# A change to a kernel

A Trainium2 kernel in raw Bass. Each change is traced through the code before it is run; then its result is given, and at the end why.

## The inputs

From the reference program:

~~~python
kernel_name = 'mk_recurrent_d1_jaxref_r8_1110f9'
~~~

The reference program's inputs, by name, type and shape:

~~~text
L0_attn_hidden_states: float32 [4, 512, 256]
L0_attn_qkv_w: float32 [3072, 256]
L0_attn_g_w: float32 [2048, 256]
L0_attn_b_w: float32 [16, 256]
L0_attn_gk_w: float32 [16, 256]
L0_attn_conv_w: float32 [3072, 4]
L0_attn_out_norm_w: float32 [128]
L0_attn_o_w: float32 [256, 2048]
L0_ffn_w1: float32 [704, 256]
L0_ffn_w2: float32 [704, 256]
L0_ffn_w3: float32 [256, 704]
~~~

## The kernel

This version passes the check below. Parts that the changes do not touch are left out, as marked.

~~~python
from contextlib import ExitStack
import concourse.bass as bass
from concourse import mybir
F32 = mybir.dt.float32
BF16 = mybir.dt.bfloat16
I32 = mybir.dt.int32
ALU = mybir.AluOpType
ACT = mybir.ActivationFunctionType
AX = mybir.AxisListType
P = 128
NB = 4
HG = 4
NC = 4
SEQ = NC * P
NG = 4
NI = NB * NG
D = 256
KD = D // P
F = 704
FM = 6
# ... lines 21 to 26 stand in the diff
C_CAU, C_IND, C_THREE = 834, 962, 1474
C_END = C_THREE + P
class Count:
    def __init__(self, sem, per, step=1, start=0):
        self.sem, self.per, self.step, self.start = sem, per, step, start
    def after(self, n, k):
        return (n * self.per + k) * self.step + self.start
def wait(eng, count, n, k):
# ... lines 35 to 59 stand in the diff
        for s in CORE:
            if s[0] == "L":
                yield s, c, 0
            elif s[0] == "R":
                yield (s, c - 1, 0) if c else (s, NC - 1, -1)
# ... lines 65 to 71 stand in the diff
        for name, j, shift in STEPS:
            n = k + shift
            if name in stages and not (isinstance(n, int) and not 0 <= n < NI):
                stages[name](n, (parity + shift) % 2, j)
    body(-1, 1)
    body(0, 0)
    with eng.Fori(0, (NI - 2) // 2) as i:
        body(2 * i + 1, 1)
        body(2 * i + 2, 0)
    body(NI - 1, 1)
    body(NI, 0)
RSQRT_STEPS = 3 + 3 * NEWTON
def rsqrt_steps(dve, sem, done, x, h, y, t):
    dve.wait_ge(sem, done)
    dve.tensor_scalar(h, x, -0.5, None, ALU.mult).then_inc(sem, 1)
    dve.tensor_scalar(y.bitcast(I32), x.bitcast(I32), 1, None, ALU.arith_shift_right).then_inc(sem, 1)
    dve.wait_ge(sem, done + 2)
    dve.tensor_scalar(y.bitcast(I32), y.bitcast(I32), -1.0, RSQRT_SEED, ALU.mult, ALU.add).then_inc(sem, 1)
    for i in range(NEWTON):
        dve.wait_ge(sem, done + 3 + 3 * i)
        dve.tensor_tensor(t, y, y, ALU.mult).then_inc(sem, 1)
        dve.wait_ge(sem, done + 4 + 3 * i)
        dve.tensor_tensor(t, t, h, ALU.mult).then_inc(sem, 1)
        dve.wait_ge(sem, done + 5 + 3 * i)
        dve.scalar_tensor_tensor(y, t, 1.5, y, ALU.add, ALU.mult).then_inc(sem, 1)
def attention_kernel(nc, x, wa, cw, bgk, wo, onw, w1t, w2t, w3t, cst, rows, diag, tri_d, out):
    ctx = ExitStack()
    with ctx:
        def sb(name, shape, dt=F32):
            return ctx.enter_context(nc.sbuf_tensor(name, shape, dt))
        def two(name, cols, dt=F32):
            return [sb(f"{name}{j}", [P, cols], dt) for j in range(2)]
        xnT = sb("xnT", [P, KD, NB * SEQ])
        acc = sb("acc", [P, NB * NC * D])
        cs = sb("cs", [P, C_ALL])
# ... lines 107 to 110 left out
        GX = sb("GX", [P, NC, HG * P], BF16)
        eG, eGC, wK = sb("eG", [P, NI * 16]), sb("eGC", [P, NI * 16]), sb("wK", [P, NI * 16])
# ... lines 113 to 137 stand in the diff
            return ctx.enter_context(nc.semaphore(name))
        def heads(t, c=None):
            a = t[:, :] if c is None else t[:, c * SEQ:(c + 1) * SEQ]
            return a.rearrange("p (h t) -> p h t", h=HG)
        def halves(t, c, odd, w):
            a = t[:, c * SEQ:(c + 1) * SEQ] if not isinstance(t, bass.AP) else t
            return a.rearrange("p (g a u) -> p g a u", a=2, u=w)[:, :, odd, :]
        def each(v, n=P):
            return v.unsqueeze(2).to_broadcast([P, v.shape[1], n])
        ident = cs[:, C_ID:C_ID + P]
# ... lines 148 to 156 left out
        with nc.Block() as block:
# ... lines 158 to 175 left out
            @block.gpsimd
            def _(pool):
# ... lines 178 to 187 stand in the diff
                    pool.tensor_copy(cau[:, c * P:(c + 1) * P], c0[:, C_CAU - C_ALL:C_CAU - C_ALL + P]).then_inc(s_init, 1)
                pool.tensor_copy(one3[:, :], c0[:, C_THREE - C_ALL:C_THREE - C_ALL + P]).then_inc(s_init, 1)
# ... lines 190 to 249 left out
            def _(act):
# ... lines 251 to 257 left out
                act.wait_ge(s_cum, 1)
                act.activation(eG[:, :], banks[1][:, 0:256], ACT.Exp).then_inc(s_eg, 1)
# ... lines 260 to 265 stand in the diff
                for q in range(8):
                    kk, tq = q // 4, q % 4
# ... lines 268 to 281 left out
                pe.wait_ge(s_g, 10)
                for q, src in enumerate((Gs, Gs, Hs, Hs)):
# ... lines 284 to 296 stand in the diff
        def wait_bank(pe, name, n):
            j, m = RING_AT[name] - BANKS, n
            while True:
                if j < 0:
                    j, m = j + len(RING), m - 1
                    if isinstance(m, int) and m < 0:
                        return
                use = RING[j]
                here = use is not None
# ... lines 306 to 312 stand in the diff
            @block.tensor
            def _(pe):
                def project(n, p, t):
                    name = f"P{t}" if t < 6 else f"G{t - 6}"
                    if t in (0, 2, 6):
# ... lines 318 to 338 stand in the diff
                        wait(pe, C[ready], n, k)
                        wait_bank(pe, name, n)
                        t = src[p] if isinstance(src, list) else src
                        for c in range(NC):
                            mm = pe.transpose(bank(name)[:, c * P:(c + 1) * P], t[:, c * P:(c + 1) * P], ident)
                        mm.then_inc(C[done].sem, 1)
# ... lines 345 to 353 stand in the diff
                    wait(pe, C["sq"], n, 2 + c)
                    if c == 0:
# ... lines 356 to 359 left out
                    mm.then_inc(C["sqp"].sem, 1)
# ... lines 361 to 380 left out
                    mm.then_inc(C["otp"].sem, 1)
# ... lines 382 to 389 left out
                def half(t, c, odd, w):
                    a = halves(t, c or 0, odd, w)
                    n = a.shape[1] // HG
                    return [a[:, h * n:(h + 1) * n, :] for h in range(HG)]
                def pair(b, h, o):
# ... lines 395 to 436 stand in the diff
                    if c == 0:
# ... lines 438 to 440 left out
                    pe.matmul(bO[:, :], KT[p][:, c * P:(c + 1) * P], S[:, :], start=True, stop=True).then_inc(C["ks"].sem, 1)
                def rb(n, p, c):
                    if c:
                        wait(pe, C["rr"], n, c)
                    else:
                        wait(pe, C["vn"], n, 1)
# ... lines 447 to 454 stand in the diff
                    wait(pe, C["pt"], n, c + 1)
                    if c:
                        wait(pe, C["qt"], n, c)
                    else:
                        wait(pe, C["oe"], n, 0)
                    for h in range(HG):
# ... lines 461 to 467 stand in the diff
                        return
                    wait(pe, C["kh"], n, c + 1)
# ... lines 470 to 482 stand in the diff
            def _(act):
                def conv_start(n, p, t):
                    if t == 0:
# ... lines 486 to 493 stand in the diff
                    if t < 2:
                        wait(act, C["gate"], n - 1, HG)
                    act.activation(th[t % 2][:, :], cacc[t % 2][:, :], ACT.Tanh, scale=0.5).then_inc(C["th"].sem, 1)
                def gate_tanh(n, p, h):
                    wait(act, C["proj"], n, 7 + h)
                    if h < 2:
                        wait(act, C["silu"], n, 6)
                    else:
# ... lines 502 to 521 stand in the diff
                    act.activation(PT[p][:, c * SEQ:(c + 1) * SEQ], bank(f"E{c}")[:, :], ACT.Exp).then_inc(C["e"].sem, 1)
# ... lines 523 to 526 left out
                    act.activation(gr[:, :], bank(f"QR{c}")[:, :], ACT.Exp).then_inc(C["eq"].sem, 1)
                def lc(n, p, c):
                    wait(act, C["x32"], n, c + 1)
                    act.mul(halves(X32, 0, 0, 32), bX[:, 0:256].rearrange("p (g u) -> p g u", u=32), -1.0).then_inc(C["xe32"].sem, 1)
                def le(n, p, c):
                    wait(act, C["x64"], n, c + 1)
# ... lines 533 to 549 stand in the diff
                    last.then_inc(C["fs"].sem, 1)
                bodies(act, dict(P=conv_start, H=silu_tanh, G=gate_tanh, GS=gram_scaled, TK=k_rows, TV=v_rows, E=decay,
                                  QR=row_decay, OT=scale_out, Lc=lc, Le=le, Lf=lf, Rb=rb, Rc=rc))
# ... lines 553 to 560 stand in the diff
                        dve.scalar_tensor_tensor(a[:, d:SEQ], b[:, 0:SEQ - d], cwt[:, t, 3 - d:4 - d], a[:, d:SEQ],
                                                 ALU.mult, ALU.add).then_inc(C["conv"].sem, 1)
# ... lines 563 to 576 left out
                    dve.scalar_tensor_tensor(dst, a, 1.0, b, ALU.add, ALU.mult).then_inc(C["silu"].sem, 1)
                def gate(n, p, h):
                    wait(dve, C["th"], n, 7 + h)
                    wait(dve, C["ot"], n - 2, 4)
# ... lines 581 to 615 stand in the diff
                    t = PT[p][:, c * SEQ:(c + 1) * SEQ]
                    dve.scalar_tensor_tensor(t, bank(f"QK{c}")[:, :], rk[p][:, c:c + 1], t,
                                             ALU.mult, ALU.mult).then_inc(C["pt"].sem, 1)
                def la(n, p, c):
                    wait(dve, C["x16"], n, c + 1)
                    neg = cs[:, C_NEG:C_NEG + 64].unsqueeze(1).to_broadcast([P, HG, 64])
                    dve.tensor_tensor(halves(Xf, 0, 0, 16).rearrange("p (h m) u -> p h m u", h=HG),
                                      bX[:, 0:256].rearrange("p (h m u) -> p h m u", h=HG, m=4),
# ... lines 624 to 648 stand in the diff
                    if c < NC - 1:
                        wait(dve, C["su"], n, c + 1)
                        if c == 0:
                            dve.tensor_copy(S[:, :], bS[:, :]).then_inc(C["s"].sem, 1)
                        else:
                            wait(dve, C["s"], n, c)
                            for h in range(HG):
                                j = 4 * c + h
                                s = S[:, h * P:(h + 1) * P]
                                last = dve.scalar_tensor_tensor(s, s, dec[p][:, j:j + 1], bS[:, h * P:(h + 1) * P],
                                                                ALU.mult, ALU.add)
                            last.then_inc(C["s"].sem, 1)
# ... lines 661 to 677 stand in the diff
                    sg = SG[p][:, :].rearrange("p (h t) -> p h t", h=HG)[:, :, c * P:(c + 1) * P]
                    dve.scalar_tensor_tensor(heads(OT[c % 2]), bank(f"OT{c}")[:, :].rearrange("p (h t) -> p h t", h=HG),
                                             wv[:, 0:1], sg, ALU.mult, ALU.mult).then_inc(C["ot"].sem, 1)
                def add_out(n, p, c):
# ... lines 682 to 689 stand in the diff
                    if t:
# ... lines 691 to 693 left out
                    pool.tensor_tensor(sqr[:, :], KT[p][:, :], KT[p][:, :], ALU.mult).then_inc(C["sq"].sem, 1)
# ... lines 695 to 699 left out
                    pool.tensor_tensor(sqr[:, :], q, q, ALU.mult).then_inc(C["sq"].sem, 1)
# ... lines 701 to 711 left out
                def invert_blocks(n, p, _):
# ... lines 713 to 731 left out
                    for a, src in ((0, blkU[:, :, :].rearrange("p r t -> p t r")), (1, blkU[:, :, :])):
                        for half, mcol in ((0, C_EVEN), (1, C_ODD)):
                            last = pool.tensor_tensor(blkO[:, a, :, 16 * half:16 * half + 16], src,
# ... lines 735 to 751 stand in the diff
                    pool.tensor_tensor(heads(Kh[c % 2]), k, each(wk[p][:, 4 * c:4 * c + 4]), ALU.mult).then_inc(C["kh"].sem, 1)
                def square_o(n, p, c):
                    wait(pool, C["oe"], n, c + 1)
# ... lines 755 to 767 stand in the diff
                def row_parts(n):
                    wait(sp, C["ep"], n - 1, 4)
                    wait(sp, C["qrp"], n - 1, 3)
                    i = n % NI
                    for a in range(3):
                        g = rows[bass.ds(i * 16, 16), a, :].rearrange("(o r) t -> o r t", o=1)
                        sp.dma_start(GX[a:a + 1].rearrange("p c (h t) -> p (c h) t", h=HG), g).then_inc(C["rowl"].sem, 16)
                        h = rows[bass.ds(256 + i * 16, 16), a, :].rearrange("(c h) t -> h c t", h=HG)
                        sp.dma_start(HX[3 + 4 * a:7 + 4 * a], h).then_inc(C["rowl"].sem, 16)
                def out_weights(n):
                    wait(sp, C["outp"], n - 1, 4)
                    sp.dma_start(wot[:], wo[bass.ds(n % NG, 1)].rearrange("a p h d -> (a p) h d")).then_inc(C["wol"].sem, 16)
                def blocks_out(n, p):
                    wait(sp, C["bp"], n, 4)
                    for b in range(8):
                        src = BP[p][16 * b:16 * b + 16, :].rearrange("p (u t) -> p u t", t=P)[:, :, 16 * b:16 * b + 16]
                        dst = diag.rearrange("(u b) r t -> b r u t", b=8)[b]
                        sp.dma_start(dst, src).then_inc(C["dgw"].sem, 16)
# ... lines 786 to 821 stand in the diff
                with sp.Fori(0, (NI - 2) // 2) as i:
                    body(2 * i + 1, 1)
                    out_weights(2 * i + 1)
# ... lines 825 to 838 stand in the diff
        tg = [Kh[j][:, 0:D] for j in range(2)]
        ug = [OT[j][:, 0:D] for j in range(2)]
# ... lines 841 to 890 left out
                def split(b):
                    at = bass.ds(b * SEQ, SEQ)
                    r = xnT[:, :, at]
                    for j in range(3):
                        if j:
                            dve.wait_ge(f_lo, b * 5 + 2 * j)
                        dve.tensor_copy(parts[j][:, :, at], r).then_inc(f_lo, 1)
                        if j < 2:
                            dve.wait_ge(f_lo, b * 5 + 2 * j + 1)
                            dve.tensor_tensor(r, r, parts[j][:, :, at], ALU.subtract).then_inc(f_lo, 1)
# ... lines 901 to 979 left out
def kernel(**inputs):
# ... lines 981 to 992 left out
        "wa": tiles.reshape(NG, NT, P, KD, P).transpose(0, 4, 1, 3, 2),
# ... lines 994 to 1002 left out
    args = {k[3:]: nc.dram_tensor(k, v.shape, mb.dt.from_np(v.dtype), kind="ExternalInput").ap() for k, v in arrays.items()}
    args["rows"] = nc.dram_tensor("rows", (4 * P, 3, P), BF16, kind="Internal").ap()
    args["diag"] = nc.dram_tensor("diag", (P, 16, 16), F32, kind="Internal").ap()
    args["tri_d"] = nc.dram_tensor("tri_d", (P, 2, 16, 32), F32, kind="Internal").ap()
# ... lines 1007 to 1010 left out
~~~

## The check

Each version is built for the chip and then run in the instruction-level simulator with its race detector on. The run must end, and the outputs must be finite and agree with the reference within bounds. A version can fail by a data race, a semaphore race, a deadlock, NaN or inf, wrong values, a read of memory that it has not written, or a refusal by the build. The simulator fills memory that was never written with NaN and refuses most reads of bytes that still belong to an earlier tile.

## Change 1, to the kernel above

~~~diff
--- before.py
+++ after.py
@@ -21,6 +21,7 @@
 FR = F - (FM - 1) * P
 NT = 2 * HG + 2
 RSQRT_SEED = float(0x5F3759DF)
+OUT_EPS = 1e-5
 NEWTON = 3
 C_ID, C_TRI, C_STR, C_ONES, C_EYE, C_NEG, C_EVEN, C_ODD = 0, 128, 256, 384, 512, 768, 832, 833
 C_ALL = 834
@@ -35,25 +36,31 @@
     v = count.after(n, k)
     if not isinstance(v, int) or v > count.start:
         eng.wait_ge(count.sem, v)
-RING = [
-    ("P0", "conv", 3, 0), ("P1", "conv", 6, 0), ("SK", "nk", 1, 0), ("GR", "gh", 1, 0), ("TV", "vn", 1, 0),
-    ("TK", "kn", 1, 0), ("GT", "gr", 1, 0), ("E0", "e", 1, 0), ("E1", "e", 2, 0), ("E2", "e", 3, 0),
-    ("E3", "e", 4, 0), ("P2", "conv", 9, 0), ("P3", "conv", 12, 0), ("OT0", "ot", 1, 1), ("P4", "conv", 15, 0),
-    ("OUT0", "acc", 1, 1), ("P5", "conv", 18, 0), ("OT1", "ot", 2, 1), ("SQ0", "nq", 1, 0), ("OUT1", "acc", 2, 1),
-    ("QK0", "pt", 1, 0), ("QK1", "pt", 2, 0), ("OT2", "ot", 3, 1), ("QK2", "pt", 3, 0), ("OUT2", "acc", 3, 1),
-    ("QK3", "pt", 4, 0), ("OT3", "ot", 4, 1), ("QR1", "eq", 1, 0), ("QR2", "eq", 2, 0), ("OUT3", "acc", 4, 1),
-    ("QR3", "eq", 3, 0), ("G0", "gate", 1, 0), ("G1", "gate", 2, 0), ("G2", "gate", 3, 0), ("G3", "gate", 4, 0),
-    None,
-]
-RING_AT = {u[0]: j for j, u in enumerate(RING) if u}
-BANKS = 3
 CORE = "La . Ra . Lb . Lc . Rb . Ld . Le . Rc . Lf .".split()
 FILL = [
-    ["P0", "P1", "H0", "H1 SK", "GR", "TV", "TK GS", "GT E0", "E1"],
-    ["FN E2", "E3", "P2", "P3 H2", "OT0 H3", "P4", "OUT0 H4", "P5", "OT1 H5"],
-    ["SQ0 SQ1", "OUT1", "SQ2 SQ3", "QK0", "QK1", "OT2 IV", "QK2", "OUT2", "QK3"],
-    ["OT3", "QR1 QR2", "OUT3", "QR3", "G0", "G1", "G2", "G3", ""],
+    ["P0", "P1", "", "C0", "H0 GR", "C1 SK", "H1 TV", "GS P2", "TK GT"],
+    ["FN E0", "E1", "P3", "C2 E2", "H2 E3", "C3 OT0", "H3", "OUT0", "OT1 P4"],
+    ["OUT1", "P5", "IV", "C4", "H4 OT2", "C5", "H5 OUT2 OT3", "SQ0 OUT3", "SQ1 G0"],
+    ["SQ2", "SQ3 QK0", "QK1", "QK2 QR1", "QR2 G1", "QK3 QR3", "G2", "G3", ""],
 ]
+BACK = ("FN", "OT", "OUT")
+FREED = {"P": ("raw", 6), "SK0": ("nk", 1), "GR0": ("gh", 1), "TV0": ("vn", 1), "TK0": ("kn", 1), "GT0": ("gr", 1),
+         "E": ("e", 4), "OT": ("ot", 4), "OUT": ("acc", 4), "SQ0": ("nq", 1), "QK": ("pt", 4), "QR": ("eq", 3),
+         "G": ("gate", 4)}
+BANKS = 3
+def ring():
+    uses = []
+    for stage in " ".join(" ".join(f) for f in FILL).split():
+        name = stage.rstrip("0123456789")
+        j = int(stage[len(name):] or 0)
+        if name in FREED:
+            uses.append((stage, FREED[name][0], j if name == "QR" else j + 1, name in BACK))
+        elif f"{name}{j}" in FREED:
+            uses.append((f"{name}{j}", FREED[f"{name}{j}"][0], 1, False))
+    return uses + [None] * (-len(uses) % BANKS)
+RING = ring()
+RING_AT = {u[0]: j for j, u in enumerate(RING) if u}
+assert not any(u[3] for u in RING[-BANKS:] if u)
 def steps():
     for c in range(NC):
         gaps = iter(FILL[c])
@@ -65,7 +72,7 @@
             else:
                 for f in next(gaps).split():
                     name = f.rstrip("0123456789")
-                    yield name, int(f[len(name):] or 0), -1 if name in ("FN", "OT", "OUT") else 1
+                    yield name, int(f[len(name):] or 0), -1 if name in BACK else 1
 STEPS = list(steps())
 def bodies(eng, stages):
     def body(k, parity):
@@ -113,25 +120,27 @@
         wv = sb("wv", [P, 1])
         KT, Kn, Vn = two("KT", SEQ), two("Kn", SEQ), two("Vn", SEQ)
         QT, SG, BP, PT = two("QT", 4 * SEQ), two("SG", 4 * SEQ), two("BP", 4 * SEQ), two("PT", 4 * SEQ)
-        rk, cq, so = two("rk", NC), two("cq", 16), two("so", 16)
+        rk, eq2, so = two("rk", NC), two("eq2", 16), two("so", 16)
         wk, sR, dec = two("wk", 16), two("sR", 16), two("dec", 16)
-        T16, U16, OB = sb("T16", [P, 4 * SEQ]), sb("U16", [P, 4 * SEQ]), sb("OB", [P, 4 * SEQ])
-        wt = sb("wt", [P, NT, KD, P])
+        T, U = sb("T", [P, 4 * SEQ]), two("U", 4 * SEQ)
+        OB = sb("OB", [P, 4 * SEQ])
+        wt = sb("wt", [P, 6, KD, P])
         wot = sb("wot", [P, HG, D])
         cwt = sb("cwt", [P, 6, 4])
-        cacc, th = two("cacc", SEQ), two("th", SEQ)
+        xr, cacc, th = two("xr", SEQ), two("cacc", SEQ), two("th", SEQ)
         sqr = sb("sqr", [P, SEQ])
         VT = sb("VT", [P, SEQ])
         gr = sb("gr", [P, SEQ])
         gsb = VT
         Xf, X32, X64 = sb("Xf", [P, SEQ]), sb("X32", [P, SEQ]), sb("X64", [P, HG * 64])
-        T32, U32 = sb("T32", [P, SEQ]), two("U32", SEQ)
-        Rb, Yb, S, o2 = sb("Rb", [P, SEQ]), sb("Yb", [P, SEQ]), sb("S", [P, SEQ]), sb("o2", [P, SEQ])
+        RY = sb("RY", [P, SEQ])
+        S, o2 = sb("S", [P, SEQ]), sb("o2", [P, SEQ])
         Kh, OT = two("Kh", SEQ), two("OT", SEQ)
         blkB, blkU, blkt = sb("blkB", [P, 16, 16]), sb("blkU", [P, 16, 16]), sb("blkt", [P, 64])
         blkO = sb("blkO", [P, 2, 16, 32])
         newton = [sb(f"newton{j}", [P, 16]) for j in range(4)]
-        fo = sb("fo", [P, 16])
+        kx, fx, fo = sb("kx", [P, NC]), sb("fx", [P, 16]), sb("fo", [P, 16])
+        nhalf = sb("nhalf", [P, 16])
         banks = [ctx.enter_context(nc.psum_tensor(f"bank{j}", [P, 512], F32)) for j in range(8)]
         bX, bZ, bO, bY, bS = banks[3:8]
         def sem(name):
@@ -178,10 +187,11 @@
                 for t in (Xf, X32, X64, HX, GX):
                     pool.memset(t[:], 0.0).then_inc(s_init, 1)
                 pool.memset(acc[:, :], 0.0).then_inc(s_init, 1)
-                for t in (T16, U16):
+                for t in (T, *U):
                     pool.memset(t[:, :], 0.0).then_inc(s_init, 1)
+                pool.memset(nhalf[:, :], -0.5).then_inc(s_init, 1)
                 pool.wait_ge(s_c, 32)
-                pool.wait_ge(s_init, 8)
+                pool.wait_ge(s_init, 10)
                 for c in range(NC):
                     pool.tensor_copy(GX[:, c, :], c0[:, C_IND - C_ALL:C_IND - C_ALL + 512]).then_inc(s_init, 1)
                     pool.tensor_copy(HX[:, c, :], c0[:, C_THREE - C_ALL:C_THREE - C_ALL + P]).then_inc(s_init, 1)
@@ -260,6 +270,8 @@
                 act.activation(eGC[:, :], banks[1][:, 256:512], ACT.Exp).then_inc(s_eg, 1)
                 act.wait_ge(s_w, 1)
                 act.activation(wK[:, :], Ws, ACT.Exp).then_inc(s_eg, 1)
+                act.wait_ge(s_eg, 1)
+                act.mul(eG[:, :], eG[:, :], -1.0).then_inc(s_eg, 1)
             @block.tensor
             def _(pe):
                 pe.wait_ge(s_c, 32)
@@ -284,13 +296,13 @@
                     mm = pe.transpose(banks[2][:, q * P:(q + 1) * P], src[:, (q % 2) * P:(q % 2 + 1) * P], ident)
                 mm.then_inc(s_rt, 1)
         C = {name: Count(sem(name), per) for name, per in dict(
-            proj=NT, acc_=6, conv=18, th=6 + HG, silu=6, sq=5, stat=1, sqp=4, nk=RSQRT_STEPS + 4, nq=RSQRT_STEPS + 2,
+            proj=NT, raw=6, conv=18, th=6 + HG, silu=6, sq=5, stat=1, sqp=4, nk=1, kn_=1, ks_=3, nq=1,
             tkp=1, kn=1, tvp=1, vn=1, grp=1, gh=1, gtp=1, gr=1, ep=4, e=4, bp=4, qkp=4, pt=4, qrp=3, eq=3, qt=3,
-            gate=4, sub=33, x16=4, xm=4, z16=4, u32=4, cp=4, x32=4, xe32=4, z32=4, u64=4, x64=4, xe64=4, z64=4, uf=4,
-            ks=3, rr=3, y=4, ye=4, o=4, oe=4, su=3, s=3, kh=3, o2=4, sr=4, nf=RSQRT_STEPS + 4, fs=4, otp=4, ot=4,
+            gate=4, sub=33, x16=4, xm=4, z16=4, u32=4, x32=4, xe32=4, z32=4, u64=4, x64=4, xe64=4, z64=4, uf=4,
+            ks=3, rr=3, y=4, ye=4, o=4, oe=4, su=3, s=3, kh=3, o2=4, sr=4, fx=1, nf=1, clr=3, tclr=4, fs=4, otp=4, ot=4,
             outp=4, acc=4).items()}
         C["outp"].start = 1
-        for name, per in dict(wkv=1, wq=1, wg=1, cl=1, wol=1, rowl=6, dgw=8, dgr=1, tuw=2, tur=16).items():
+        for name, per in dict(wkv=1, wq=1, wg=1, cl=1, wol=1, rowl=6, dgw=8, dgr=1, tuw=2, tr=8, ur=8).items():
             C[name] = Count(sem(name + "_dma"), per, 16)
         def bank(name):
             return banks[RING_AT[name] % BANKS]
@@ -306,7 +318,7 @@
                 if here and isinstance(m, int):
                     here = 2 <= m < NI + 2 if use[3] else m < NI
                 if here:
-                    wait(pe, C[use[1]], m - 2 * use[3], use[2])
+                    wait(pe, C[use[1]], m - 2 if use[3] else m, use[2])
                     return
                 j -= BANKS
         with nc.Block() as block:
@@ -318,21 +330,21 @@
                         wait(pe, C[{0: "wkv", 2: "wq", 6: "wg"}[t]], n, 1)
                     wait_bank(pe, name, n)
                     for kk in range(KD):
-                        mm = pe.matmul(bank(name)[:, :], wt[:, t, kk, :], xnT[:, kk, bass.ds((n // NG) * SEQ, SEQ)],
+                        mm = pe.matmul(bank(name)[:, :], wt[:, t if t < 6 else t - 4, kk, :], xnT[:, kk, bass.ds((n // NG) * SEQ, SEQ)],
                                        start=(kk == 0), stop=(kk == KD - 1))
                     mm.then_inc(C["proj"].sem, 1)
                 def gram(n, p, _):
                     wait(pe, C["silu"], n, 1)
-                    wait_bank(pe, "GR", n)
+                    wait_bank(pe, "GR0", n)
                     for c in range(NC):
                         kc = KT[p][:, c * P:(c + 1) * P]
-                        mm = pe.matmul(bank("GR")[:, c * P:(c + 1) * P], kc, kc, start=True, stop=True)
+                        mm = pe.matmul(bank("GR0")[:, c * P:(c + 1) * P], kc, kc, start=True, stop=True)
                     mm.then_inc(C["grp"].sem, 1)
                 def gram_t(n, p, _):
                     wait(pe, C["gh"], n, 1)
-                    wait_bank(pe, "GT", n)
+                    wait_bank(pe, "GT0", n)
                     for c in range(NC):
-                        mm = pe.transpose(bank("GT")[:, c * P:(c + 1) * P], gsb[:, c * P:(c + 1) * P], ident)
+                        mm = pe.transpose(bank("GT0")[:, c * P:(c + 1) * P], gsb[:, c * P:(c + 1) * P], ident)
                     mm.then_inc(C["gtp"].sem, 1)
                 def rows_of(src, ready, k, name, done):
                     def go(n, p, _):
@@ -345,9 +357,9 @@
                     return go
                 def stats_k(n, p, _):
                     wait(pe, C["sq"], n, 1)
-                    wait_bank(pe, "SK", n)
+                    wait_bank(pe, "SK0", n)
                     for c in range(NC):
-                        mm = pe.matmul(bank("SK")[:, c:c + 1], sqr[:, c * P:(c + 1) * P], cs[:, C_ONES:C_ONES + 1],
+                        mm = pe.matmul(bank("SK0")[:, c:c + 1], sqr[:, c * P:(c + 1) * P], cs[:, C_ONES:C_ONES + 1],
                                        start=True, stop=True)
                     mm.then_inc(C["stat"].sem, 1)
                 def stats_q(n, p, c):
@@ -395,42 +407,43 @@
                     return b[:, o + 64 * h:o + 64 * h + 64]
                 def la(n, p, c):
                     if c == 0:
-                        wait(pe, C["tur"], n, 16)
+                        wait(pe, C["ur"], n, 8)
+                        wait(pe, C["tr"], n, 8)
+                        wait(pe, C["clr"], n - 2, 3)
+                        wait(pe, C["tclr"], n - 1, 4)
                     wait(pe, C["xe64"], n, c)
                     for h in range(HG):
-                        mm = pe.matmul(pair(bX, h, 0), heads(BP[p], c)[:, h, :], half(T16, c, 0, 16)[h], start=True, stop=True)
+                        mm = pe.matmul(pair(bX, h, 0), heads(BP[p], c)[:, h, :], half(T, c, 0, 16)[h], start=True, stop=True)
                     mm.then_inc(C["x16"].sem, 1)
                 def lb_(n, p, c):
                     wait(pe, C["xm"], n, c + 1)
                     wait(pe, C["uf"], n, c)
                     for h in range(HG):
-                        pe.matmul(pair(bZ, h, 0), heads(U16, c)[:, h, :], half(Xf, None, 0, 16)[h], start=True, stop=True)
-                        mm = pe.matmul(pair(bZ, h, 256), heads(Xf)[:, h, :], half(U16, c, 1, 16)[h], start=True, stop=True)
+                        pe.matmul(pair(bZ, h, 0), heads(U[p], c)[:, h, :], half(Xf, None, 0, 16)[h], start=True, stop=True)
+                        mm = pe.matmul(pair(bZ, h, 256), heads(Xf)[:, h, :], half(U[p], c, 1, 16)[h], start=True, stop=True)
                     mm.then_inc(C["z16"].sem, 1)
                 def lc(n, p, c):
                     wait(pe, C["u32"], n, c + 1)
-                    wait(pe, C["cp"], n, c + 1)
-                    for h in range(HG):
-                        mm = pe.matmul(pair(bX, h, 0), heads(BP[p], c)[:, h, :], half(T32, None, 0, 32)[h], start=True, stop=True)
+                    for h in range(HG):
+                        mm = pe.matmul(pair(bX, h, 0), heads(BP[p], c)[:, h, :], half(T, c, 0, 32)[h], start=True, stop=True)
                     mm.then_inc(C["x32"].sem, 1)
                 def ld(n, p, c):
                     wait(pe, C["xe32"], n, c + 1)
-                    u = U32[c % 2]
-                    for h in range(HG):
-                        pe.matmul(bZ[0:64, 32 * h:32 * h + 32], heads(u)[:, h, 0:64], heads(X32)[:, h, 0:32], start=True, stop=True)
-                    for h in range(HG):
-                        mm = pe.matmul(pair(bZ, h, 256), heads(X32)[:, h, :], half(u, None, 1, 32)[h], start=True, stop=True)
+                    for h in range(HG):
+                        pe.matmul(bZ[0:64, 32 * h:32 * h + 32], heads(U[p], c)[:, h, 0:64], heads(X32)[:, h, 0:32], start=True, stop=True)
+                    for h in range(HG):
+                        mm = pe.matmul(pair(bZ, h, 256), heads(X32)[:, h, :], half(U[p], c, 1, 32)[h], start=True, stop=True)
                     mm.then_inc(C["z32"].sem, 1)
                 def le(n, p, c):
                     wait(pe, C["u64"], n, c + 1)
                     for h in range(HG):
-                        mm = pe.matmul(bX[64:128, 64 * h:64 * h + 64], heads(BP[p], c)[:, h, 64:128], heads(T32)[:, h, 0:64],
+                        mm = pe.matmul(bX[64:128, 64 * h:64 * h + 64], heads(BP[p], c)[:, h, 64:128], heads(T, c)[:, h, 0:64],
                                        start=True, stop=True)
                     mm.then_inc(C["x64"].sem, 1)
                 def lf(n, p, c):
                     wait(pe, C["xe64"], n, c + 1)
                     for h in range(HG):
-                        mm = pe.matmul(bZ[0:64, 64 * h:64 * h + 64], X64[:, 64 * h:64 * h + 64], heads(U32[c % 2])[:, h, 64:128],
+                        mm = pe.matmul(bZ[0:64, 64 * h:64 * h + 64], X64[:, 64 * h:64 * h + 64], heads(U[p], c)[:, h, 64:128],
                                        start=True, stop=True)
                     mm.then_inc(C["z64"].sem, 1)
                 def ra(n, p, c):
@@ -447,8 +460,8 @@
                     wait(pe, C["uf"], n, c + 1)
                     wait(pe, C["ye"], n, c)
                     for h in range(HG):
-                        rhs = Rb[:, h * P:(h + 1) * P] if c else Vn[p][:, 0:P]
-                        mm = pe.matmul(bY[:, h * P:(h + 1) * P], heads(U32[c % 2])[:, h, :], rhs, start=True, stop=True)
+                        rhs = RY[:, h * P:(h + 1) * P] if c else Vn[p][:, 0:P]
+                        mm = pe.matmul(bY[:, h * P:(h + 1) * P], heads(U[p], c)[:, h, :], rhs, start=True, stop=True)
                     mm.then_inc(C["y"].sem, 1)
                 def rc(n, p, c):
                     wait(pe, C["ye"], n, c + 1)
@@ -461,7 +474,7 @@
                         if c:
                             pe.matmul(bO[:, h * P:(h + 1) * P], heads(QT[p], c)[:, h, :], S[:, h * P:(h + 1) * P],
                                       start=True, stop=False)
-                        mm = pe.matmul(bO[:, h * P:(h + 1) * P], heads(PT[p], c)[:, h, :], Yb[:, h * P:(h + 1) * P],
+                        mm = pe.matmul(bO[:, h * P:(h + 1) * P], heads(PT[p], c)[:, h, :], RY[:, h * P:(h + 1) * P],
                                        start=(c == 0), stop=True)
                     mm.then_inc(C["o"].sem, 1)
                     if c == NC - 1:
@@ -470,13 +483,13 @@
                     if c == 0:
                         wait(pe, C["s"], n, 0)
                     for h in range(HG):
-                        mm = pe.matmul(bS[:, h * P:(h + 1) * P], Kh[c % 2][:, h * P:(h + 1) * P], Yb[:, h * P:(h + 1) * P],
+                        mm = pe.matmul(bS[:, h * P:(h + 1) * P], Kh[c % 2][:, h * P:(h + 1) * P], RY[:, h * P:(h + 1) * P],
                                        start=True, stop=True)
                     mm.then_inc(C["su"].sem, 1)
                 pe.sem_inc(C["outp"].sem, 1)
                 bodies(pe, dict(
                     P=project, G=lambda n, p, t: project(n, p, t + 6), GR=gram, GT=gram_t,
-                    TK=rows_of(KT, "silu", 1, "TK", "tkp"), TV=rows_of(VT, "silu", 2, "TV", "tvp"),
+                    TK=rows_of(KT, "silu", 1, "TK0", "tkp"), TV=rows_of(VT, "silu", 2, "TV0", "tvp"),
                     SK=stats_k, SQ=stats_q, E=exponent, QR=row_g, QK=qk, OT=out_t, OUT=out_proj,
                     La=la, Lb=lb_, Lc=lc, Ld=ld, Le=le, Lf=lf, Ra=ra, Rb=rb, Rc=rc))
             @block.scalar
@@ -486,8 +499,9 @@
                         wait(act, C["cl"], n, 1)
                     wait(act, C["proj"], n, t + 1)
                     wait(act, C["silu"], n, t - 1)
+                    act.copy(xr[t % 2][:, :], bank(f"P{t}")[:, :])
                     act.activation(cacc[t % 2][:, :], bank(f"P{t}")[:, :], ACT.Identity,
-                                   scale=cwt[:, t, 3:4]).then_inc(C["acc_"].sem, 1)
+                                   scale=cwt[:, t, 3:4]).then_inc(C["raw"].sem, 1)
                 def silu_tanh(n, p, t):
                     wait(act, C["conv"], n, 3 * t + 3)
                     wait(act, C["silu"], n, t - 1)
@@ -502,20 +516,21 @@
                         wait(act, C["gate"], n, h - 1)
                     act.activation(th[h % 2][:, :], bank(f"G{h}")[:, :], ACT.Tanh, scale=0.5).then_inc(C["th"].sem, 1)
                 def gram_scaled(n, p, _):
-                    wait(act, C["nk"], n, RSQRT_STEPS + 1)
+                    wait(act, C["kn_"], n, 1)
                     wait(act, C["grp"], n, 1)
+                    wait(act, C["tvp"], n, 1)
                     for c in range(NC):
-                        last = act.activation(gsb[:, c * P:(c + 1) * P], bank("GR")[:, c * P:(c + 1) * P], ACT.Identity,
+                        last = act.activation(gsb[:, c * P:(c + 1) * P], bank("GR0")[:, c * P:(c + 1) * P], ACT.Identity,
                                               scale=rk[p][:, c:c + 1])
                     last.then_inc(C["gh"].sem, 1)
                 def k_rows(n, p, _):
                     wait(act, C["tkp"], n, 1)
                     wait(act, C["kh"], n - 2, 3)
-                    act.copy(Kn[p][:, :], bank("TK")[:, :]).then_inc(C["kn"].sem, 1)
+                    act.copy(Kn[p][:, :], bank("TK0")[:, :]).then_inc(C["kn"].sem, 1)
                 def v_rows(n, p, _):
                     wait(act, C["tvp"], n, 1)
                     wait(act, C["rr"], n - 2, 3)
-                    act.mul(Vn[p][:, :], bank("TV")[:, :], 0.5).then_inc(C["vn"].sem, 1)
+                    act.mul(Vn[p][:, :], bank("TV0")[:, :], 0.5).then_inc(C["vn"].sem, 1)
                 def decay(n, p, c):
                     wait(act, C["ep"], n, c + 1)
                     wait(act, C["o"], n - 2, c + 1)
@@ -533,17 +548,17 @@
                     act.mul(X64[64:128, :], bX[64:128, 0:256], -1.0).then_inc(C["xe64"].sem, 1)
                 def lf(n, p, c):
                     wait(act, C["z64"], n, c + 1)
-                    act.copy(heads(U32[c % 2])[0:64, :, 64:128],
+                    act.copy(heads(U[p], c)[0:64, :, 64:128],
                              bZ[0:64, 0:256].rearrange("p (h u) -> p h u", h=HG)).then_inc(C["uf"].sem, 1)
                 def rb(n, p, c):
                     wait(act, C["y"], n, c + 1)
-                    act.copy(Yb[:, :], bY[:, :]).then_inc(C["ye"].sem, 1)
+                    act.copy(RY[:, :], bY[:, :]).then_inc(C["ye"].sem, 1)
                 def rc(n, p, c):
                     wait(act, C["o"], n, c + 1)
                     wait(act, C["otp"], n - 1, c + 1)
                     act.copy(OB[:, c * SEQ:(c + 1) * SEQ], bO[:, :]).then_inc(C["oe"].sem, 1)
                 def scale_out(n, p, c):
-                    wait(act, C["nf"], n, RSQRT_STEPS + 4)
+                    wait(act, C["nf"], n, 1)
                     for h in range(HG):
                         o = OB[:, c * SEQ + h * P:c * SEQ + (h + 1) * P]
                         last = act.activation(o, o, ACT.Identity, scale=fo[:, 4 * c + h:4 * c + h + 1])
@@ -553,8 +568,8 @@
             @block.vector
             def _(dve):
                 def conv(n, p, t):
-                    wait(dve, C["acc_"], n, t + 1)
-                    a, b = cacc[t % 2], bank(f"P{t}")
+                    wait(dve, C["raw"], n, t + 1)
+                    a, b = cacc[t % 2], xr[t % 2]
                     for d in range(1, 4):
                         if d > 1:
                             wait(dve, C["conv"], n, 3 * t + d - 1)
@@ -581,35 +596,22 @@
                     dve.scalar_tensor_tensor(SG[p][:, h * SEQ:(h + 1) * SEQ], th[h % 2][:, :], 1.0, bank(f"G{h}")[:, :],
                                              ALU.add, ALU.mult).then_inc(C["gate"].sem, 1)
                 def stats_k(n, p, _):
-                    tx, hx, ty, tt = (t[:, 0:NC] for t in newton)
                     wait(dve, C["stat"], n, 1)
-                    dve.tensor_scalar(tx, bank("SK")[:, 0:NC], 4e-6, None, ALU.add).then_inc(C["nk"].sem, 1)
-                    rsqrt_steps(dve, C["nk"].sem, C["nk"].after(n, 1), tx, hx, rk[p][:, :], tt)
-                    wait(dve, C["nk"], n, RSQRT_STEPS + 1)
-                    wait(dve, C["kh"], n - 2, 3)
-                    r = each(rk[p][:, :], HG)
-                    g = bass.ds(n * 16, 16)
-                    def by(t):
-                        return t.rearrange("p (c h) -> p c h", c=NC)
-                    dve.tensor_tensor(by(wk[p][:, :]), by(wK[:, g]), r, ALU.mult).then_inc(C["nk"].sem, 1)
-                    dve.scalar_tensor_tensor(by(sR[p][:, :]), by(eG[:, g]), -1.0, r, ALU.mult, ALU.mult).then_inc(C["nk"].sem, 1)
-                    dve.tensor_copy(dec[p][:, :], eGC[:, g]).then_inc(C["nk"].sem, 1)
+                    dve.tensor_scalar(kx[:, :], bank("SK0")[:, 0:NC], 4e-6, None, ALU.add).then_inc(C["nk"].sem, 1)
                 def gram_cols(n, p, _):
                     wait(dve, C["gtp"], n, 1)
+                    wait(dve, C["kn_"], n, 1)
                     wait(dve, C["qt"], n - 1, 3)
                     for c in range(NC):
-                        last = dve.scalar_tensor_tensor(gr[:, c * P:(c + 1) * P], bank("GT")[:, c * P:(c + 1) * P],
+                        last = dve.scalar_tensor_tensor(gr[:, c * P:(c + 1) * P], bank("GT0")[:, c * P:(c + 1) * P],
                                                         rk[p][:, c:c + 1], cs[:, C_STR:C_STR + P], ALU.mult, ALU.mult)
                     last.then_inc(C["gr"].sem, 1)
                 def stats_q(n, p, c):
                     if c < NC - 1:
                         return
-                    tx, hx, ty, tt = (t[:, :] for t in newton)
                     wait(dve, C["sqp"], n, 4)
-                    dve.tensor_scalar(tx, bank("SQ0")[:, 0:16], 4e-6, None, ALU.add).then_inc(C["nq"].sem, 1)
-                    rsqrt_steps(dve, C["nq"].sem, C["nq"].after(n, 1), tx, hx, ty, tt)
-                    wait(dve, C["nq"], n, RSQRT_STEPS + 1)
-                    dve.tensor_scalar(cq[p][:, :], ty, float(P) ** -0.5, None, ALU.mult).then_inc(C["nq"].sem, 1)
+                    dve.tensor_scalar(eq2[p][:, :], bank("SQ0")[:, 0:16], OUT_EPS * P, OUT_EPS * P * 4e-6,
+                                      ALU.mult, ALU.add).then_inc(C["nq"].sem, 1)
                 def weigh(n, p, c):
                     wait(dve, C["qkp"], n, c + 1)
                     wait(dve, C["bp"], n, c + 1)
@@ -624,25 +626,29 @@
                                       neg.rearrange("p h (m u) -> p h m u", m=4), ALU.mult).then_inc(C["xm"].sem, 1)
                 def lb_(n, p, c):
                     wait(dve, C["z16"], n, c + 1)
-                    dve.tensor_tensor(halves(T32, 0, 0, 16), bZ[:, 0:256].rearrange("p (g u) -> p g u", u=16),
-                                      halves(T16, c, 0, 16), ALU.add)
-                    dve.tensor_tensor(halves(U32[c % 2], 0, 1, 16), bZ[:, 256:512].rearrange("p (g u) -> p g u", u=16),
-                                      halves(U16, c, 1, 16), ALU.add).then_inc(C["u32"].sem, 1)
+                    dve.tensor_tensor(halves(T, c, 0, 16), bZ[:, 0:256].rearrange("p (g u) -> p g u", u=16),
+                                      halves(T, c, 0, 16), ALU.add)
+                    dve.tensor_tensor(halves(U[p], c, 1, 16), bZ[:, 256:512].rearrange("p (g u) -> p g u", u=16),
+                                      halves(U[p], c, 1, 16), ALU.add).then_inc(C["u32"].sem, 1)
                 def ld(n, p, c):
                     wait(dve, C["z32"], n, c + 1)
-                    u = heads(U32[c % 2])
+                    u = heads(U[p], c)
                     z = bZ[:, 256:512].rearrange("p (h m u) -> p h m u", h=HG, m=2)
                     dve.tensor_copy(u[0:32, :, 32:64], z[0:32, :, 0, :])
-                    dve.tensor_copy(heads(T32)[32:64, :, 0:32], bZ[32:64, 0:128].rearrange("p (h u) -> p h u", h=HG))
+                    dve.tensor_copy(heads(T, c)[32:64, :, 0:32], bZ[32:64, 0:128].rearrange("p (h u) -> p h u", h=HG))
                     dve.tensor_copy(u[64:96, :, 96:128], z[64:96, :, 1, :]).then_inc(C["u64"].sem, 1)
+                def lf(n, p, c):
+                    wait(dve, C["x64"], n, c + 1)
+                    dve.memset(heads(T, c)[32:64, :, 0:32], 0.0).then_inc(C["tclr"].sem, 1)
                 def ra(n, p, c):
                     if c == 0:
                         return
                     wait(dve, C["ks"], n, c)
                     wait(dve, C["vn"], n, 1)
+                    wait(dve, C["ks_"], n, 3)
                     for h in range(HG):
                         j = 4 * c + h
-                        last = dve.scalar_tensor_tensor(Rb[:, h * P:(h + 1) * P], bO[:, h * P:(h + 1) * P], sR[p][:, j:j + 1],
+                        last = dve.scalar_tensor_tensor(RY[:, h * P:(h + 1) * P], bO[:, h * P:(h + 1) * P], sR[p][:, j:j + 1],
                                                         Vn[p][:, c * P:(c + 1) * P], ALU.mult, ALU.add)
                     last.then_inc(C["rr"].sem, 1)
                 def rc(n, p, c):
@@ -661,17 +667,14 @@
                     wait(dve, C["o2"], n, c + 1)
                     dve.tensor_reduce(so[p][:, 4 * c:4 * c + 4], heads(o2), AX.X, ALU.add).then_inc(C["sr"].sem, 1)
                 def out_factor(n, p, _):
-                    tx, hx, ty, tt = (t[:, :] for t in newton)
                     wait(dve, C["sr"], n, 4)
-                    wait(dve, C["nq"], n, RSQRT_STEPS + 2)
-                    dve.tensor_tensor(tx, so[p][:, :], cq[p][:, :], ALU.mult).then_inc(C["nf"].sem, 1)
-                    wait(dve, C["nf"], n, 1)
-                    dve.scalar_tensor_tensor(tx, tx, 1.0 / P, cq[p][:, :], ALU.mult, ALU.mult).then_inc(C["nf"].sem, 1)
-                    wait(dve, C["nf"], n, 2)
-                    dve.tensor_scalar(tx, tx, 1e-5, None, ALU.add).then_inc(C["nf"].sem, 1)
-                    rsqrt_steps(dve, C["nf"].sem, C["nf"].after(n, 3), tx, hx, ty, tt)
-                    wait(dve, C["nf"], n, RSQRT_STEPS + 3)
-                    dve.tensor_tensor(fo[:, :], ty, cq[p][:, :], ALU.mult).then_inc(C["nf"].sem, 1)
+                    wait(dve, C["nq"], n, 1)
+                    wait(dve, C["nf"], n - 1, 1)
+                    dve.scalar_tensor_tensor(fx[:, :], so[p][:, :], 1.0 / P, eq2[p][:, :], ALU.mult, ALU.add).then_inc(C["fx"].sem, 1)
+                    wait(dve, C["y"], n, 4)
+                    u = U[p][:, :].rearrange("p (u t) -> p u t", t=P)
+                    for b in range(3):
+                        dve.memset(u[32 * b:32 * b + 32, :, 32 * b + 32:P], 0.0).then_inc(C["clr"].sem, 1)
                 def gated(n, p, c):
                     wait(dve, C["otp"], n, c + 1)
                     wait(dve, C["outp"], n, max(c - 1, 0))
@@ -682,8 +685,8 @@
                     wait(dve, C["outp"], n, c + 1)
                     a = acc[:, bass.ds((n // NG) * (NC * D) + c * D, D)]
                     dve.tensor_tensor(a, bank(f"OUT{c}")[:, 0:D], a, ALU.add).then_inc(C["acc"].sem, 1)
-                bodies(dve, dict(P=conv, H=silu, G=gate, SK=stats_k, GT=gram_cols, SQ=stats_q, QK=weigh,
-                                  La=la, Lb=lb_, Ld=ld, Ra=ra, Rc=rc, FN=out_factor, OT=gated, OUT=add_out))
+                bodies(dve, dict(C=conv, H=silu, G=gate, SK=stats_k, GT=gram_cols, SQ=stats_q, QK=weigh,
+                                  La=la, Lb=lb_, Ld=ld, Lf=lf, Ra=ra, Rc=rc, FN=out_factor, OT=gated, OUT=add_out))
             @block.gpsimd
             def _(pool):
                 def square_k(n, p, t):
@@ -735,17 +738,26 @@
                                                       cs[:, mcol:mcol + 1].unsqueeze(2).to_broadcast([P, 16, 16]), ALU.mult)
                             if half:
                                 last.then_inc(sub.sem, 1)
-                def lb_(n, p, c):
-                    wait(pool, C["x16"], n, c + 1)
-                    if c == 0:
-                        wait(pool, C["tur"], n, 16)
-                    one = cs[:, C_ONES:C_ONES + 1].unsqueeze(2).to_broadcast([P, 16, 16])
-                    pool.tensor_tensor(halves(T32, 0, 1, 16), halves(T16, c, 1, 16), one, ALU.mult)
-                    pool.tensor_copy(halves(U32[c % 2], 0, 0, 16), halves(U16, c, 0, 16)).then_inc(C["cp"].sem, 1)
+                def norm_k(n, p, _):
+                    wait(pool, C["nk"], n, 1)
+                    wait(pool, C["rr"], n - 2, 3)
+                    wait(pool, C["s"], n - 2, 3)
+                    pool.tensor_tensor(rk[p][:, :], kx[:, :], nhalf[:, 0:NC], ALU.pow).then_inc(C["kn_"].sem, 1)
+                    r, g = each(rk[p][:, :], HG), bass.ds(n * 16, 16)
+                    def by(t):
+                        return t.rearrange("p (c h) -> p c h", c=NC)
+                    wait(pool, C["kn_"], n, 1)
+                    pool.tensor_tensor(by(wk[p][:, :]), by(wK[:, g]), r, ALU.mult).then_inc(C["ks_"].sem, 1)
+                    pool.tensor_tensor(by(sR[p][:, :]), by(eG[:, g]), r, ALU.mult).then_inc(C["ks_"].sem, 1)
+                    pool.tensor_copy(dec[p][:, :], eGC[:, g]).then_inc(C["ks_"].sem, 1)
+                def norm_o(n, p, _):
+                    wait(pool, C["fx"], n, 1)
+                    wait(pool, C["fs"], n - 1, 4)
+                    pool.tensor_tensor(fo[:, :], fx[:, :], nhalf[:, :], ALU.pow).then_inc(C["nf"].sem, 1)
                 def k_scaled(n, p, c):
                     if c == NC - 1:
                         return
-                    wait(pool, C["nk"], n, RSQRT_STEPS + 4)
+                    wait(pool, C["ks_"], n, 3)
                     wait(pool, C["kn"], n, 1)
                     wait(pool, C["su"], n, c - 1 if c else 0)
                     k = Kn[p][:, c * P:(c + 1) * P].unsqueeze(1).to_broadcast([P, HG, P])
@@ -755,13 +767,17 @@
                     wait(pool, C["sr"], n, c)
                     o = OB[:, c * SEQ:(c + 1) * SEQ]
                     pool.tensor_tensor(o2[:, :], o, o, ALU.mult).then_inc(C["o2"].sem, 1)
-                bodies(pool, dict(H=square_k, SQ=square_q, E=build_b, QR=q_decay, IV=invert_blocks, Lb=lb_, Ra=k_scaled, Rc=square_o))
+                bodies(pool, dict(H=square_k, SQ=square_q, E=build_b, QR=q_decay, IV=invert_blocks, SK=norm_k, FN=norm_o, Ra=k_scaled, Rc=square_o))
             @block.sync
             def _(sp):
                 def weights(n, name, lo, hi):
-                    wait(sp, C["proj"], n - 1, hi)
+                    wait(sp, C["proj"], n - 1, 2 if lo == 0 else NT)
                     sp.dma_start(wt[:, lo:hi], wa[bass.ds(n % NG, 1), :, lo:hi].rearrange("a p t k o -> (a p) t k o")
                                  ).then_inc(C[name].sem, 16)
+                def gate_weights(n):
+                    wait(sp, C["proj"], n, 6)
+                    sp.dma_start(wt[:, 2:6], wa[bass.ds(n % NG, 1), :, 6:NT].rearrange("a p t k o -> (a p) t k o")
+                                 ).then_inc(C["wg"].sem, 16)
                 def taps(n):
                     wait(sp, C["conv"], n - 1, 18)
                     sp.dma_start(cwt[:], cw[bass.ds(n % NG, 1)].rearrange("a p t i -> (a p) t i")).then_inc(C["cl"].sem, 16)
@@ -786,36 +802,36 @@
                     wait(sp, C["dgw"], n, 8)
                     wait(sp, C["sub"], n - 1, 34 - 1)
                     sp.dma_start(blkB[:], diag).then_inc(C["dgr"].sem, 16)
-                def inverses(n):
+                def store_inverses(n):
                     wait(sp, C["sub"], n, 33)
-                    if not (isinstance(n, int) and n == 0):
-                        wait(sp, C["tur"], n - 1, 16)
+                    wait(sp, C["ur"], n - 1, 8)
+                    wait(sp, C["tr"], n - 1, 8)
                     for a in range(2):
                         sp.dma_start(tri_d[:, a], blkO[:, a]).then_inc(C["tuw"].sem, 16)
                     wait(sp, C["tuw"], n, 2)
-                    wait(sp, C["z16"], n - 1, 4)
-                    wait(sp, C["u32"], n - 1, 4)
-                    wait(sp, C["cp"], n - 1, 4)
-                    for a, t in enumerate((T16, U16)):
-                        for b in range(8):
-                            lo = 32 * (b // 2)
-                            dst = t[16 * b:16 * b + 16, :].rearrange("p (u t) -> p u t", t=P)[:, :, lo:lo + 32]
-                            src = tri_d[:, a].rearrange("(u b) r t -> b r u t", b=8)[b]
-                            sp.dma_start(dst, src).then_inc(C["tur"].sem, 16)
+                def place_inverses(t, a, name):
+                    for b in range(8):
+                        lo = 32 * (b // 2)
+                        dst = t[16 * b:16 * b + 16, :].rearrange("p (u t) -> p u t", t=P)[:, :, lo:lo + 32]
+                        src = tri_d[:, a].rearrange("(u b) r t -> b r u t", b=8)[b]
+                        sp.dma_start(dst, src).then_inc(C[name].sem, 16)
                 def body(k, p):
-                    n = k + 1
-                    blocks_out(n, (p + 1) % 2)
+                    n, q = k + 1, (p + 1) % 2
                     weights(n + 1, "wkv", 0, 2)
+                    blocks_out(n, q)
+                    gate_weights(n)
+                    taps(n + 1)
+                    store_inverses(n)
+                    wait(sp, C["y"], n - 2, 4)
+                    place_inverses(U[q], 1, "ur")
+                    row_parts(n + 1)
+                    wait(sp, C["x64"], n - 1, 4)
+                    place_inverses(T, 0, "tr")
                     weights(n + 1, "wq", 2, 6)
-                    taps(n + 1)
-                    inverses(n)
-                    row_parts(n + 1)
-                    weights(n + 1, "wg", 6, NT)
                 weights(0, "wkv", 0, 2)
                 taps(0)
                 row_parts(0)
                 weights(0, "wq", 2, 6)
-                weights(0, "wg", 6, NT)
                 out_weights(0)
                 body(-1, 1)
                 body(0, 0)
@@ -825,14 +841,14 @@
                     body(2 * i + 2, 0)
                     out_weights(2 * i + 2)
                 out_weights(NI - 1)
-                for name, m in (("wkv", 1), ("wq", 1), ("wg", 1), ("cl", 1), ("rowl", 6)):
+                for name, m in (("wkv", 1), ("wq", 1), ("cl", 1), ("rowl", 6)):
                     wait(sp, C[name], NI, m)
         FP = FM * P
         raw = [QT[0][:, 0:KD * F], QT[1][:, 0:KD * F], PT[0][:, 0:5 * D], PT[0][0:FR, 5 * D:6 * D]]
         w12 = [t[:, 0:KD * FP // 2].bitcast(BF16).rearrange("p (k f) -> p k f", k=KD) for t in (PT[1], SG[0])]
         lowt = BP[0][:, 0:KD * F]
         q3 = BP[1][:, 0:6 * D].rearrange("p (m d) -> p m d", m=6)
-        parts = [t[:, :].bitcast(BF16).rearrange("p (k t) -> p k t", k=KD) for t in (T16, U16, OB)]
+        parts = [t[:, :].bitcast(BF16).rearrange("p (k t) -> p k t", k=KD) for t in (T, U[0], OB)]
         hid = [QT[m // 3][:, (m % 3) * SEQ:(m % 3 + 1) * SEQ] for m in range(6)]
         xin = [Kn[j][:, 0:D] for j in range(2)]
         fin = [Vn[j][:, 0:D] for j in range(2)]
~~~

### Trace

1. Hunks in order.
- `OUT_EPS`: a constant.
- `RING`: generated from a new `FILL`; DVE convolution becomes stage `C`.
- Buffers: `eq2`, `xr`, `kx`, `fx`, `nhalf` are new; `T` and `U` (two) replace `T16/U16/T32/U32`; `RY` replaces `Rb/Yb`; `wt` shrinks to 6.
- Init: `s_init` threshold 10; `eG` negated.
- Counts: `raw, kn_, ks_, fx, clr, tclr, tr, ur`.
- PE: indexing of `wt`, `T`, `U`, `RY`.
- ACT: copy to `xr`, a `tvp` wait.
- DVE: factors, in-place `T/U`, clears.
- Pool: `norm_k`, `norm_o`; `lb_` removed.
- SP: reordered loads. The final phase aliases `T, U[0], OB`.

2. Ring. Generated positions: P0 0, P1 1, GR0 2, SK0 3, TV0 4, P2 5, TK0 6, GT0 7, E0 8, E1 9, P3 10, E2 11, E3 12, OT0 13, OUT0 14, OT1 15, P4 16, OUT1 17, P5 18, OT2 19, OUT2 20, OT3 21, SQ0 22, OUT3 23, G0 24, QK0 25, QK1 26, QK2 27, QR1 28, QR2 29, G1 30, QK3 31, QR3 32, G2 33, G3 34, None 35. 36 divides by 3. The last three hold no BACK use, so the assert holds. SQ1 to SQ3 keep bank 1 until QK0 waits `nq` 1, and DVE increments that after `sqp` 4.

3. Does a bank wait deadlock?
- P2 waits GR0's `gh`. ACT's GS needs `kn_`, `grp`, `tvp`; SK, GR and TV all stand earlier.
- P3 waits `gr`; gram_cols needs `gtp`, `kn_` and `qt` n-1,3, all earlier.
- P4 waits `ot` 1 and P5 `ot` 2; OT0 and OT1 precede them.
- OT3 waits `raw` 6; ACT's P5 needs silu count 4, H3, earlier.
- QK3 waits QR1's `eq` 1, issued before it. Even a Pool wait on all four `qkp` in the omitted `q_decay` makes no cycle, since QK3 needs only `eq` 1.
- At n=0, P4's predecessor OT0 fails `2 <= m`, and the walk continues to P3. No cycle appears.

4. `xr`. ACT copies P{t} into `xr[t % 2]`, then writes `cacc` and increments `raw`. Can the bank be reused before the copy finishes? The Trainium skill gives ScalarE a strict FIFO, so the increment covers the copy. Overwrite at t=2 waits silu count 1, meaning C0 has used `xr[0]`. DVE reads after `raw` t+1. Closed.

5. `wt`. Gate weights land in 2:6; G0..G3 use t-4 = 2..5. `gate_weights(n)` waits `proj` n,6, so P2..P5 are done. `wq` for n+1 waits `proj` n,10; `wkv` waits count 2. Each such proj count implies PE already waited on the preceding load, so increments of two loads never mix.

6. Key norm. DVE writes `kx`; Pool waits `nk`, computes pow with `nhalf` (memset before the Block), waits its own `kn_`, then writes `wk`, `sR`, `dec`. All operands are SBUF, which Pool may use. WAR on `sR`: `rr` n-2,3; on `dec`: `s` n-2,3; `wk` is read by Pool itself, and the same `s` wait covers that, since PE waits `kh` 3 before `su` 3 and DVE waits `su` 3 before `s` 3. `rk` n-2 was read in earlier DVE and ACT stages, which `nk` n reaches through DVE order and the Gram chain. `kx` is rewritten after `stat` n, which follows Pool's square_k n, later than norm_k n-1. DVE's `ra` waits `ks_` 3; `rc` uses `dec` only for c≥1. The sign moved into `eG`, whose in-place mul waits `s_eg` 1.

7. Output norm. The old factor is cq/sqrt(so·cq²/P + 1e-5), with 1/cq² = P(sq+4e-6). Dividing gives 1/sqrt(so/P + 1e-5·P·(sq+4e-6)). `eq2` holds exactly the second term. `fx` is protected by `nf` n-1, `fo` by `fs` n-1,4. `eq2` of n is written at SQ3, after FN(n-2) in the same body.

8. `RY`. For c=1 DVE writes R after `ks` 1; PE issued that after rc(0), whose matmuls read Y. The Trainium skill states matmuls complete in program order, so both `bO` and `bS` readers are finished. ACT overwrites R with Y only after `y` c+1, the end of R's read. For c=0 PE reads `Vn`, and `y` n,1 follows rc(3) of n-1. Closed.

9. `T`. `lb_` adds the even 16-column halves in place; La has read them. `ld` adds [32:64, 0:32]; Le reads; DVE `lf` zeroes it after `x64` c+1. SP's placement waits `x64` n-1,4 and writes only diagonal 32-blocks, disjoint from the memset. La(n,0) waits `tr` 8 and `tclr` n-1,4. The removed Pool copy and `cp` wait leave no consumer: odd halves now already sit in `T`.

10. `U`. Off-diagonal writes are [0:32,32:64], [64:96,96:128] and ACT's [0:64,64:128]. Clears cover rows 0:32 cols 32:128, rows 32:64 cols 64:128, rows 64:96 cols 96:128, so all are covered. They follow `y` n,4, the last read. Placement for n+2 waits the same `y` and touches diagonal blocks only. La(n) waits `clr` n-2,3: n=2 gives 3, a middle n=8 gives 21, n=15 gives 42. Parities: SP's body(-1,1) gives q=0 for n=0, and FN's k-1 shares parity with k+1.

11. DMA counts. `ur` and `tr` get 8 × 16 each. The next store waits both for n-1, so `tri_d` is not overwritten under a read and increments do not mix. At n=0 the helper skips a threshold of 0.

12. Does SP order hang? For body k: `proj` n,2; `bp` n,4; `proj` n,6; `conv` n,18; `sub` 33; `y` n-2; `ep`, `qrp` 3; `x64` k,4; `proj` n,10. Pool's IV needs `dgr`, issued before `gate_weights`. None needs an event from La(k+1). `out_weights` still follows OUT(k-1).

13. `gsb` aliases `VT`. GS overwrites VT only after TV's transpose: ACT's own TV stage, `v_rows`, already waits `tvp` n,1 ahead of GS, and the new `wait(act, C["tvp"], n, 1)` repeats it.

14. Init and space. Memsets count 5+1+3+1 = 10. Any other waits on `s_init` and `s_eg` are omitted and cannot be settled. Large buffers balance: +2048 (`T/U`) +1024 (`xr`) -1536 (`T32/U32`) -512 (`RY`) -1024 (`wt`) = 0 columns. Small additions are about 144 bytes, which likely fit; the space was not summed.

15. Weighing. No fault is found. The riskiest new access is the reuse of `U[p]` across DVE clear, DMA placement and PE read. It is closed by `wait(pe, C["clr"], n - 2, 3)`, the `ur` wait and SP's `y` n-2 wait. Residual risk lies in Pool `ALU.pow` acceptance and omitted waits. The forecast is a pass.

Verdict before the run: it passes the check (chance of passing: 80 in 100).

### Result

The version passed the check.

## Why change 1 passed

A near version deadlocked:

~~~text
DeadlockException: Deadlock detected!
simulate(): machine quiescent with 6 timeline(s) still parked — deadlock:
  Core 0: PE waits for DVE, DVE waits for PE.
  The program has branches, so an instruction said to be still to come may never run.
  Core 0: PE is stuck at I-845 (RegisterAlu, just before kernel.py:416): tclr (Sem175) is 3 and must be >= 4. DVE I-3355 (Memset, kernel.py:665) would add 1, but comes 33 instructions after I-3285, where DVE is stuck; 12 more instructions would add to it.
[cut]
~~~

From that version to this one:

~~~diff
--- before.py
+++ after.py
@@ -638,4 +638,7 @@
                     dve.tensor_copy(heads(T, c)[32:64, :, 0:32], bZ[32:64, 0:128].rearrange("p (h u) -> p h u", h=HG))
                     dve.tensor_copy(u[64:96, :, 96:128], z[64:96, :, 1, :]).then_inc(C["u64"].sem, 1)
+                def lf(n, p, c):
+                    wait(dve, C["x64"], n, c + 1)
+                    dve.memset(heads(T, c)[32:64, :, 0:32], 0.0).then_inc(C["tclr"].sem, 1)
                 def ra(n, p, c):
                     if c == 0:
@@ -662,6 +665,4 @@
                                                                 ALU.mult, ALU.add)
                             last.then_inc(C["s"].sem, 1)
-                    wait(dve, C["x64"], n, c + 1)
-                    dve.memset(heads(T, c)[32:64, :, 0:32], 0.0).then_inc(C["tclr"].sem, 1)
                     wait(dve, C["o2"], n, c + 1)
                     dve.tensor_reduce(so[p][:, 4 * c:4 * c + 4], heads(o2), AX.X, ALU.add).then_inc(C["sr"].sem, 1)
@@ -686,5 +687,5 @@
                     dve.tensor_tensor(a, bank(f"OUT{c}")[:, 0:D], a, ALU.add).then_inc(C["acc"].sem, 1)
                 bodies(dve, dict(C=conv, H=silu, G=gate, SK=stats_k, GT=gram_cols, SQ=stats_q, QK=weigh,
-                                  La=la, Lb=lb_, Ld=ld, Ra=ra, Rc=rc, FN=out_factor, OT=gated, OUT=add_out))
+                                  La=la, Lb=lb_, Ld=ld, Lf=lf, Ra=ra, Rc=rc, FN=out_factor, OT=gated, OUT=add_out))
             @block.gpsimd
             def _(pool):
~~~

The weakest point is the new PE wait in `la`, `wait(pe, C["tclr"], n - 1, 4)`. The body order in `steps()` decides whether it can be met: an "R" stage of chunk 3 is yielded as `(s, NC - 1, -1)`, so it runs in chunk 0 of the next body, after that body's La. An "L" stage runs in its own chunk.

In the near version the memset sat in DVE's `rc`. Before PE reached La of n=1, only rc of chunks 0 to 2 of n=0 had run, so `tclr` was 3. The wait needs 4. The fourth memset belongs to rc(0, 3). Its own wait, `x64` count 4, is already met by Le of body 0, but in DVE's order it stands behind la(1, 0), which waits for the `x16` that PE's La(1, 0) would give, and behind ra(0, 3), which waits for a `ks` that PE gives only after La(1, 0). The message shows this: PE stuck with "tclr (Sem175) is 3 and must be >= 4", and the memset 33 instructions beyond where DVE is stuck. DVE's own wait is not printed; likely it is `x16` in its `la`.

Here `def lf` and `Lf=lf` move the same memset to the Lf stage. Lf(0, 3) closes body 0. Its only explicit wait, `x64` count 4, comes from Le of the same chunk, already issued by PE. That wait also keeps the memset behind Le's read of `T`. The deciding rule comes from the code: each engine runs its stages in `STEPS` order.

The trace in hindsight. The forecast was right. No step of it fails. Step 9 came nearest to deciding the case: it quoted the memset after `x64` c+1 and La's wait on `tclr` n-1,4. It treated these only as protection for the bytes of `T`, and never asked whether DVE reaches the fourth memset before PE needs it. Step 3 searched for cycles only among bank waits, and step 12 only among SP's waits, so the cycle that the near version met was left untested. Step 15 named `U[p]` as the riskiest access instead. Step 3 could only bound the unseen `q_decay` by a supposed worst case, and step 14 left `s_init` and `s_eg` waits open. The result settles the doubts about Pool `ALU.pow` and those waits for the checker; a chip run was not run.

To carry over. When a software-pipelined kernel gains a wait on a previous iteration's last count, find the stage that makes that last increment and check that it is issued, with everything it waits for, before the waiting stage; here the R stages of the last chunk run after the next La.
